# A change to a kernel

A Trainium2 kernel in raw Bass. Each change is traced through the code before it is run; then its result is given, and at the end why.

## The inputs

From the reference program:

~~~python
kernel_name = 'mk_adaln_d1_jaxref_r8_8db4d1'
~~~

The reference program's inputs, by name, type and shape:

~~~text
L0_attn_x: float32 [8, 512, 128]
L0_attn_qkv_w: float32 [384, 128]
L0_attn_qkv_b: float32 [384]
L0_attn_proj_w: float32 [128, 128]
L0_attn_proj_b: float32 [128]
L0_ffn_W_fc: float32 [512, 128]
L0_ffn_W_proj: float32 [128, 512]
L0_c: float32 [8, 128]
L0_wmod: float32 [128, 768]
~~~

## The kernel

This version passes the check below. Parts that the changes do not touch are left out, as marked.

~~~python
import numpy as np
import concourse.bass as bass
from concourse import mybir
from contextlib import ExitStack
F32 = mybir.dt.float32
BF16 = mybir.dt.bfloat16
ALU = mybir.AluOpType
ACT = mybir.ActivationFunctionType
AX = mybir.AxisListType
P = 128
NB, SEQ, D = 8, 512, 128
H, HD = 16, 8
NT = SEQ // P
NF = 4
NPART = 3
FR = NPART * NPART * HD
MR = 2
KX = FR + MR
SCALE = 1.0 / float(np.sqrt(HD))
EPS = 1e-5
MASKED = -1e30
C = 64
NC = SEQ // C
HALVES = 2 * NB
HP = 4
HH = 2 * HP
NP = H // 2
RING = 3
S_BANKS = []
for first in (0, 2):
    S_BANKS += [[(p, i, 0)] for i in (7, 6, 5, 4) for p in (first, first + 1)]
    S_BANKS += [[(first, 3, 0), (first + 1, 3, 256)]]
    S_BANKS += [[(first, 2, 0), (first + 1, 2, 192), (first, 0, 384), (first + 1, 0, 448)]]
S_BANKS += [[(p, 1, 128 * p) for p in range(HP)]]
S_SECOND = next(k for k, bank in enumerate(S_BANKS) if bank[0][0] >= 2)
NS = len(S_BANKS)
T_BANKS = [[(p, 0, 0)] for p in range(HP)]
T_BANKS += [[(p, 1, 0), (p, 7, 448)] for p in range(HP)]
T_BANKS += [[(p, 2, 0), (p, 6, 384)] for p in range(HP)]
T_BANKS += [[(p, 3, 0), (p, 5, 320)] for p in range(HP)]
T_BANKS += [[(p, 4, 0), (p + 1, 4, 256)] for p in (0, 2)]
NU = len(T_BANKS)
PLACE_OF = {(p, kb): (v, col) for v, bank in enumerate(T_BANKS) for p, kb, col in bank}
SLOTS = NU * HALVES
PER_BATCH = 2 * NU
S_LEAD = 31
PV_ORDER = (0, 1, 7, 2, 6, 3, 5, 4)
PV_AFTER = {9: (0, 1, 7), 13: (2, 6)}
PV_LATE = {0: (3, 5), 1: (4,)}
PV_USED = [1] * 4 + [3] * 4 + [5] * 4 + [7] * 4 + [8] * 2
NPV = len(PV_ORDER)
T1, QK, V_ = 0, 1, 3
PROJ, T2, FC, Y_ = 0, 1, 2, 6
SETUP_TASKS = 3
D_TASKS = 7
FEAT_DMAS = 1 + NPART
Q_STORES = NPART
A_AT = {-15: T1, -12: QK, -8: QK + 1, 0: V_}
D_AT = {16: PROJ, 25: T2, 27: FC, 29: FC + 1, 31: FC + 2, 33: FC + 3}
Y_AT = {36: 0, 37: 1, 38: 2, 39: 3}
M_AT = 14
D_LAST = {17: PROJ, 23: T2, 24: FC, 25: FC + 1, 26: FC + 2, 27: FC + 3}
Y_LAST = {30: 0, 31: 1, 32: 2, 33: 3}
def scores_ahead(u):
    return min(NS * HALVES, -(-(u + 1) * NS // NU) + S_LEAD)
def spike_thresholds(beta=0.9, threshold=1.0, steps=5):
    f = np.float32
    def count(bits):
        y = np.array([bits], np.uint32).view(f)[0]
        mem, n = f(0), 0
        for _ in range(steps):
            reset = f(1) if mem - f(threshold) > 0 else f(0)
            mem = f(beta) * mem + y - reset * f(threshold)
            n += bool(mem - f(threshold) > 0)
        return n
    found = []
    for k in range(1, steps + 1):
        low, high = 0, int(np.array([64.0], f).view(np.uint32)[0])
        while high - low > 1:
            mid = (low + high) // 2
            low, high = (mid, high) if count(mid) < k else (low, mid)
        found.append(float(np.array([low], np.uint32).view(f)[0]))
    return found
def reach(eng, sem, count):
    if count > 0:
        eng.wait_ge(sem, count)
def adaln_kernel(nc, x, wqk, bqk, wv, bv, wo, bo, wfc, wpr, ct, wmod, cosn, sinn, place, out):
    theta = spike_thresholds()
    x_t = x.rearrange("b (t p) d -> b p t d", p=P)
    out_t = out.rearrange("b (t p) d -> b p t d", p=P)
    q_scr = nc.dram_tensor("q_scr", (2, NPART, P, SEQ), BF16, kind="Internal").ap()
    k_scr = nc.dram_tensor("k_scr", (2, NPART, P, SEQ), BF16, kind="Internal").ap()
    r_scr = nc.dram_tensor("r_scr", (2, HH, SEQ), F32, kind="Internal").ap()
    g_scr = nc.dram_tensor("g_scr", (3 * NB, P), F32, kind="Internal").ap()
    with ExitStack() as ctx:
        def sb(name, shape, dt=F32):
            return ctx.enter_context(nc.sbuf_tensor(name, shape, dt))
        def pb(name):
            return ctx.enter_context(nc.psum_tensor(name, [P, 512], F32))
        def sem(name):
            return ctx.enter_context(nc.semaphore(name))
# ... lines 102 to 111 left out
        wmod_sb = sb("wmod_sb", [P, 6 * P])
        cos_sb = sb("cos_sb", [P, SEQ])
        sin_sb = sb("sin_sb", [P, SEQ])
        ident = sb("ident", [P, P])
        identb = sb("identb", [P, P], BF16)
        causal = sb("causal", [P, P], BF16)
        causal_t = sb("causal_t", [P, P], BF16)
        ones_row = sb("ones_row", [MR, SEQ], BF16)
        minus_half = sb("minus_half", [P, NT])
        silu_e = sb("silu_e", [P, NB])
        silu_r = sb("silu_r", [P, NB])
        silu_c = sb("silu_c", [P, NB])
        mod = sb("mod", [P, 6, NB])
        sign = sb("sign", [P, 2, NB])
        big = sb("big", [P, 2, NB])
        bo_all = sb("bo_all", [P, 1])
        gate = sb("gate", [P, 3, NB])
        gate_t = sb("gate_t", [3 * NB, P])
        rows = sb("rows", [P, 3, NB, P])
        xa = sb("xa", [P, 4, NT, D])
        st1 = sb("st1", [P, NT, 6])
        mv1 = sb("mv1", [P, NT, 2])
        ve1 = sb("ve1", [P, NT])
        rs1 = sb("rs1", [P, NT])
        xn1 = sb("xn1", [P, NT, D])
        hT = sb("hT", [P, SEQ])
        rot_c = sb("rot_c", [P, 2, SEQ])
        rot_s = sb("rot_s", [P, 2, SEQ])
        whole = sb("whole", [P, 2, SEQ])
        rest = sb("rest", [P, 2, SEQ])
        parts = sb("parts", [P, 2, NPART, SEQ], BF16)
        v32 = sb("v32", [P, 2, NC * NP, 32])
        qf = sb("qf", [P, RING, HH, SEQ], BF16)
        kf = sb("kf", [P, RING, HH, SEQ], BF16)
        negmax = sb("negmax", [P, 2, NC, HP])
        mparts = sb("mparts", [P, NC, MR, HP], BF16)
        mrow = sb("mrow", [MR * HP, 2 * SEQ], BF16)
        probs = sb("probs", [P, NU, SEQ])
        o_raw = sb("o_raw", [P, 2, SEQ])
        o_t = sb("o_t", [P, SEQ])
        den = sb("den", [64, 2, 64])
        rden_c = sb("rden_c", [64, 2, 64])
        rden = sb("rden", [P, SEQ])
        o_n = sb("o_n", [P, SEQ])
        wo_g = sb("wo_g", [P, 2, P])
        xr = sb("xr", [P, NT, D])
        x1 = sb("x1", [P, NT, D])
        st2 = sb("st2", [P, NT, 6])
        mv2 = sb("mv2", [P, NT, 2])
        ve2 = sb("ve2", [P, NT])
        rs2 = sb("rs2", [P, NT])
        xn2 = sb("xn2", [P, NT, D])
        h2T = sb("h2T", [P, SEQ])
        relu = sb("relu", [P, NF, SEQ])
        sq = sb("sq", [P, NF, SEQ])
        count = sb("count", [P, 2, SEQ])
        y_sb = count[:, 1, :].rearrange("p (t d) -> p t d", d=D)
        s_bank = [pb(f"s_bank{k}") for k in range(3)]
        t_bank = [pb(f"t_bank{k}") for k in range(2)]
        o_bank = pb("o_bank")
        a_bank = pb("a_bank")
        d_bank = pb("d_bank")
        m_bank = a_bank[:, :].bitcast(BF16)
        d_bank_t = d_bank[:, :].rearrange("p (t d) -> p t d", d=D)
        last_sums, last_rows = (s_bank[1], s_bank[2]), (t_bank[0], t_bank[1])
        last_hidden = [*s_bank, t_bank[0]]
        late_hidden = [*s_bank, a_bank]
        wqk_loaded = sem("wqk_loaded")
        rotary_loaded = sem("rotary_loaded")
        wv_loaded = sem("wv_loaded")
        w2_loaded = sem("w2_loaded")
        c_loaded = sem("c_loaded")
        const_step = sem("const_step")
        const_done = sem("const_done")
        ones_made = sem("ones_made")
        ones_placed = sem("ones_placed")
        v_cleared = sem("v_cleared")
        v_placed_ones = sem("v_placed_ones")
        mod_step = sem("mod_step")
        silu_exp = sem("silu_exp")
        gates_out = sem("gates_out")
        gates_stored = sem("gates_stored")
        rows_loaded = sem("rows_loaded")
        x_loaded = [sem(f"x_loaded{k}") for k in range(4)]
        stat_step = sem("stat_step")
        var1_done = sem("var1_done")
        eps1_done = sem("eps1_done")
        rs1_done = sem("rs1_done")
        xn1_done = sem("xn1_done")
        a_ready = sem("a_ready")
        a_free = sem("a_free")
        d_ready = sem("d_ready")
        d_free = sem("d_free")
        rotated = sem("rotated")
        whole_done = sem("whole_done")
        part0_done = sem("part0_done")
        rest_done = sem("rest_done")
        part1_done = sem("part1_done")
        split_done = sem("split_done")
        q_stored = sem("q_stored")
        k_stored = sem("k_stored")
        first_feat = sem("first_feat")
        feat = [sem(f"feat{k}") for k in range(RING)]
        maxrow = [sem("maxrow0"), sem("maxrow1")]
        s_ready = sem("s_ready")
        s_free = sem("s_free")
        mhigh_done = sem("mhigh_done")
        mparts_done = sem("mparts_done")
        m_ready = sem("m_ready")
        m_free = sem("m_free")
        t_ready = sem("t_ready")
        e_done = sem("e_done")
        v_placed = sem("v_placed")
        pv_done = sem("pv_done")
        o_free = sem("o_free")
        o_moved = [sem("o_moved0"), sem("o_moved1")]
        den_moved = [sem("den_moved0"), sem("den_moved1")]
        rden_done = sem("rden_done")
        rden_stored = sem("rden_stored")
        rden_spread = sem("rden_spread")
        on_done = sem("on_done")
        wo_gated = sem("wo_gated")
        xr_done = sem("xr_done")
        x1_done = sem("x1_done")
        stat2_step = sem("stat2_step")
        var2_done = sem("var2_done")
        eps2_done = sem("eps2_done")
        rs2_done = sem("rs2_done")
        xn2_done = sem("xn2_done")
        sq_done = sem("sq_done")
        count_step = sem("count_step")
        ffn_done = sem("ffn_done")
        y_done = sem("y_done")
        gathered = sem("gathered")
        last_rden = sem("last_rden")
        last_on = sem("last_on")
        last_sq = sem("last_sq")
        last_count = sem("last_count")
        last_ffn = sem("last_ffn")
        last_y = sem("last_y")
        stored = sem("stored")
        W2_LOADS, C_LOADS = 6, 2
        final = NB - 1
        block = ctx.enter_context(nc.Block())
        def before(b, task):
            return SETUP_TASKS + D_TASKS * b + task
        def freed(b, task):
            return 2 + (D_TASKS - 1) * b + task
        @block.sync
        def _(sp):
            for dst, src in ((ct_sb[:, :], ct), (wmod_sb[:, :], wmod)):
                sp.dma_start(dst, src).then_inc(c_loaded, 16)
            sp.dma_start(xa[:, 0], x_t[0]).then_inc(x_loaded[0], 16)
            for dst, src in ((wqk_sb[:, :], wqk), (bqk_sb[:, :], bqk)):
                sp.dma_start(dst, src).then_inc(wqk_loaded, 16)
            for dst, src in ((cos_sb[:, :], cosn), (sin_sb[:, :], sinn)):
                sp.dma_start(dst, src).then_inc(rotary_loaded, 16)
            sp.dma_start(wv_sb[:, :], wv).then_inc(wv_loaded, 16)
            sp.dma_start(xa[:, 1], x_t[1]).then_inc(x_loaded[1], 16)
            for dst, src in ((bo_sb[:, :], bo), (bv_sb[:, :], bv), (wo_sb[:, :], wo), (wfc_sb[:, :], wfc),
                             (wpr_sb[:, :, :], wpr), (place_sb[:, :, :], place)):
                sp.dma_start(dst, src).then_inc(w2_loaded, 16)
            def load_x(b):
                reach(sp, xr_done, b - 3)
                reach(sp, xn1_done, b - 3)
                sp.dma_start(xa[:, b % 4], x_t[b]).then_inc(x_loaded[b % 4], 16)
            def store_part(b, qk, j):
                done = (part0_done, part1_done, split_done)[j]
                sp.wait_ge(done, 2 * b + qk + 1)
                reach(sp, feat[(2 * b - 3) % RING], 16 * FEAT_DMAS * ((2 * b - 3) // RING + 1))
                scr, stored_parts = ((q_scr, q_stored), (k_scr, k_stored))[qk]
                sp.dma_start(scr[b % 2, j], parts[:, qk, j, :]).then_inc(stored_parts, 16)
            def spread(n, pairs=slice(0, HP), done=None):
                b, half = divmod(n, 2)
                own = slice(2 * pairs.start, 2 * pairs.stop)
                heads = slice(HH * half + own.start, HH * half + own.stop)
                many = own.stop - own.start
                done = done or feat[n % RING]
                sp.wait_ge(q_stored, 16 * Q_STORES * (b + 1))
                reach(sp, t_ready, NU * (n - RING + 1))
                q_rows = q_scr[b % 2].rearrange("i (d h) c -> (i d) h c", h=H)[:, heads]
                sp.dma_start(qf[0:FR, n % RING, own],
                             q_rows.unsqueeze(1).to_broadcast([NPART * HD, NPART, many, SEQ])).then_inc(done, 16)
                sp.wait_ge(k_stored, 16 * Q_STORES * (b + 1))
                k_rows = k_scr[b % 2].rearrange("j (d h) c -> d j h c", h=H)[:, :, heads]
                m = HD * NPART
                for i in range(NPART):
                    sp.dma_start(kf[m * i:m * (i + 1), n % RING, own], k_rows).then_inc(done, 16)
            def place_maxima(n):
                sp.wait_ge(m_free, n + 1)
                dst = qf[FR:KX, n % RING].rearrange("r (p a) c -> r p (a c)", a=2)
                sp.dma_start(dst, mrow[:, :]).then_inc(maxrow[n % 2], 16)
            def move_outputs(b, half):
                sp.wait_ge(o_free, 2 * b + half + 1)
                reach(sp, on_done, b)
                for j in range(HP):
                    sp.dma_start(den[16 * j:16 * (j + 1), half, :], o_raw[32 * j + 16:32 * j + 32:HD, half, :])\
                        .then_inc(den_moved[half], 16)
                for j in range(HP):
                    to = slice(64 * half + 16 * j, 64 * half + 16 * (j + 1))
                    sp.dma_start(o_t[to, :], o_raw[32 * j:32 * j + 16, half, :]).then_inc(o_moved[half], 16)
            def spread_reciprocals(b, half):
                sp.wait_ge(rden_done, 2 * b + half + 1)
                sp.dma_start(r_scr[half].rearrange("h (q c) -> (h q) c", c=64), rden_c[:, half, :])\
                    .then_inc(rden_stored, 16)
                sp.wait_ge(rden_stored, 16 * (2 * b + half + 1))
                sp.dma_start(rden[64 * half:64 * (half + 1), :],
                             r_scr[half].unsqueeze(1).to_broadcast([HH, HD, SEQ])).then_inc(rden_spread, 16)
            def store_out(b):
                sp.wait_ge(y_done, b + 1)
                sp.dma_start(out_t[b], y_sb).then_inc(stored, 16)
            sp.wait_ge(ones_made, 1)
            sp.dma_start(kf[FR:KX].rearrange("r s h c -> r (s h) c"),
                         ones_row[:, :].unsqueeze(1).to_broadcast([MR, RING * HH, SEQ])).then_inc(ones_placed, 16)
            for qk in range(2):
                for j in range(NPART):
                    store_part(0, qk, j)
            spread(0, slice(0, 2), first_feat)
            spread(0, slice(2, HP))
            spread(1)
            load_x(2)
            sp.wait_ge(gates_out, 1)
            sp.dma_start(g_scr, gate_t[:, :]).then_inc(gates_stored, 16)
            sp.wait_ge(gates_stored, 16)
            sp.dma_start(rows[:, :, :, :].rearrange("p w b f -> p (w b f)"),
                         g_scr.rearrange("r f -> (r f)").unsqueeze(0).to_broadcast([P, 3 * NB * P]))\
                .then_inc(rows_loaded, 16)
            for j in range(NPART):
                store_part(1, 0, j)
            place_maxima(0)
            for j in range(NPART - 1):
                store_part(1, 1, j)
            for b in range(NB):
                if b + 1 < NB:
                    store_part(b + 1, 1, 2)
                    spread(2 * b + 2)
                if b > 0:
                    move_outputs(b - 1, 1)
                    spread_reciprocals(b - 1, 1)
                if b + 3 < NB:
                    load_x(b + 3)
                place_maxima(2 * b + 1)
                if b + 1 < NB:
                    spread(2 * b + 3)
                if b > 1:
                    store_out(b - 2)
                move_outputs(b, 0)
                spread_reciprocals(b, 0)
                if b + 2 < NB:
                    for j in range(NPART):
                        store_part(b + 2, 0, j)
                    store_part(b + 2, 1, 0)
                if b + 1 < NB:
                    place_maxima(2 * b + 2)
                if b + 2 < NB:
                    store_part(b + 2, 1, 1)
            store_out(final - 1)
            for part in range(2):
                sp.wait_ge(last_y, part + 1)
                sp.dma_start(out_t[final, :, 2 * part:2 * part + 2], y_sb[:, 2 * part:2 * part + 2, :])\
                    .then_inc(stored, 16)
            sp.wait_ge(stored, 16 * (NB + 1))
        @block.tensor
        def _(pe):
            def by_halves(bank, cols, weights, data, start=True, stop=True):
                for a in range(2):
                    own = slice(C * a, C * (a + 1))
                    last = nc.tensor.matmul(bank[own, cols], weights[:, own], data, start=start, stop=stop)
                return last
            def scores_for_max(k):
                n, unit = divmod(k, NS)
                if k == 0:
                    pe.wait_ge(first_feat, 16 * FEAT_DMAS)
                elif unit == (0 if n else S_SECOND):
                    pe.wait_ge(feat[n % RING], 16 * FEAT_DMAS * (n // RING + 1))
                reach(pe, s_free, k - 2)
                bank, slot = s_bank[k % 3], n % RING
                blocks = S_BANKS[unit]
                for at, (p, i, col) in enumerate(blocks):
                    keys = C * (i + 1)
                    for a in range(2):
                        nc.tensor.matmul(bank[C * a:C * (a + 1), col:col + keys],
                                         qf[0:FR, slot, 2 * p + a, C * i:C * (i + 1)],
                                         kf[0:FR, slot, 2 * p + a, 0:keys], start=at == 0, stop=False)
                for at, (p, i, col) in enumerate(blocks):
                    end = col + C * (i + 1)
                    for a in range(2):
                        last = nc.tensor.matmul(bank[C * a:C * (a + 1), end - C:end], identb[:, C * a:C * (a + 1)],
                                                causal[:, C * a:C * (a + 1)], start=False, stop=at == len(blocks) - 1)
                last.then_inc(s_ready, 1)
            def transpose_maxima(n):
                pe.wait_ge(mparts_done, n + 1)
                reach(pe, m_free, n)
                if n % 2 == 0:
                    pe.wait_ge(a_free, 3 * min(n // 2 + 2, NB))
                else:
                    pe.wait_ge(v_placed, 2 * min((n - 1) // 2 + 2, NB))
                for i in range(NC):
                    to = m_bank[0:MR * HP, :].rearrange("m (a q) -> m a q", a=2)[:, :, C * i:C * (i + 1)]
                    last = nc.tensor.transpose(to, mparts[:, i].rearrange("p r h -> p (r h)"), identb[:, :])
                last.then_inc(m_ready, 1)
            def scores_for_exp(u):
                n, v = divmod(u, NU)
                if v == 0:
                    pe.wait_ge(maxrow[n % 2], 16 * (n // 2 + 1))
                reach(pe, e_done, u - 1)
                bank, slot = t_bank[u % 2], n % RING
                blocks = T_BANKS[v]
                for at, (p, kb, col) in enumerate(blocks):
                    w = SEQ - C * kb
                    for a in range(2):
                        nc.tensor.matmul(bank[C * a:C * (a + 1), col:col + w],
                                         kf[0:KX, slot, 2 * p + a, C * kb:C * (kb + 1)],
                                         qf[0:KX, slot, 2 * p + a, C * kb:SEQ], start=at == 0, stop=False)
                for at, (p, kb, col) in enumerate(blocks):
                    for a in range(2):
                        last = nc.tensor.matmul(bank[C * a:C * (a + 1), col:col + C], identb[:, C * a:C * (a + 1)],
                                                causal_t[:, C * a:C * (a + 1)], start=False, stop=at == len(blocks) - 1)
                last.then_inc(t_ready, 1)
            def probs_times_v(n, kb):
                b, half = divmod(n, 2)
                if kb == PV_ORDER[0]:
                    pe.wait_ge(v_placed, 2 * (b + 1))
                    reach(pe, o_free, n)
                pe.wait_ge(e_done, NU * n + PLACE_OF[HP - 1, kb][0] + 1)
                w = SEQ - C * kb
                for p in range(HP):
                    v, col = PLACE_OF[p, kb]
                    last = nc.tensor.matmul(o_bank[32 * p:32 * (p + 1), C * kb:SEQ],
                                            v32[:, b % 2, NP * kb + HP * half + p, :], probs[:, v, col:col + w],
                                            start=kb == PV_ORDER[0], stop=kb == PV_ORDER[-1])
                last.then_inc(pv_done, 1)
            def a_task(b, task):
                if task == T1:
                    reach(pe, m_free, 2 * (b - 1))
                    reach(pe, v_placed, 2 * b)
                    pe.wait_ge(xn1_done, b + 1)
                    for t in range(NT):
                        last = nc.tensor.transpose(a_bank[:, P * t:P * (t + 1)], xn1[:, t, :], ident[:, :])
                elif task < V_:
                    i = task - QK
                    alone = b == 0 and i == 1
                    if alone:
                        pe.wait_ge(d_free, 1)
                    else:
                        pe.wait_ge(a_free, 3 * b + task)
                    last = by_halves(d_bank if alone else a_bank, slice(0, SEQ), wqk_sb[:, P * i:P * (i + 1)],
                                     hT[:, :])
                else:
                    pe.wait_ge(a_free, 3 * b + (2 if b == 0 else 3))
                    reach(pe, m_free, 2 * b - 1)
                    for kb in range(NC):
                        for a in range(2):
                            last = nc.tensor.matmul(a_bank[C * a:C * (a + 1), C * kb:C * (kb + 1)],
                                                    hT[:, C * kb:C * (kb + 1)], wv_sb[:, C * a:C * (a + 1)],
                                                    start=True, stop=True)
                last.then_inc(a_ready, 1)
            def d_task(b, task, tokens=range(NT)):
                if task == PROJ:
                    pe.wait_ge(gates_out, 1)
# ... lines 472 to 501 left out
            def modulation():
                pe.wait_ge(c_loaded, 16 * C_LOADS)
                pe.wait_ge(mod_step, 3)
                for j in range(6):
                    last = nc.tensor.matmul(d_bank[:, NB * j:NB * (j + 1)], wmod_sb[:, P * j:P * (j + 1)],
                                            silu_c[:, :], start=True, stop=True)
                last.then_inc(d_ready, 1)
            def values_bias():
                pe.wait_ge(a_free, 3)
                pe.wait_ge(w2_loaded, 16 * W2_LOADS)
                nc.tensor.matmul(d_bank[:, 0:1], wo_sb[:, :], bv_sb[:, :], start=True, stop=True).then_inc(d_ready, 1)
            def gates_out_of_columns():
                pe.wait_ge(mod_step, 9)
                pe.wait_ge(d_free, 2)
                nc.tensor.transpose(d_bank[0:3 * NB, 0:P], gate[:, :, :].rearrange("p w b -> p (w b)"), ident[:, :])\
                    .then_inc(d_ready, 1)
# ... lines 518 to 539 left out
            for u in range(SLOTS):
# ... lines 541 to 547 left out
                if n > 0:
                    for kb in PV_LATE.get(v, ()):
                        probs_times_v(n - 1, kb)
                if v == M_AT and n + 1 < HALVES:
                    transpose_maxima(n + 1)
                if at in A_AT and b + 1 < NB:
                    a_task(b + 1, A_AT[at])
                if at - PER_BATCH in A_AT and b + 2 < NB:
                    a_task(b + 2, A_AT[at - PER_BATCH])
                steps, products = (D_LAST, Y_LAST) if b == final else (D_AT, {})
                if at in steps and b > 0:
                    d_task(b - 1, steps[at])
                if at in products:
                    d_task(b - 1, Y_, range(products[at], products[at] + 1))
                if at + PER_BATCH in Y_AT and b > 1:
                    d_task(b - 2, Y_, range(Y_AT[at + PER_BATCH], Y_AT[at + PER_BATCH] + 1))
            for kb in (3, 5, 4):
# ... lines 565 to 584 left out
            for i in range(NF):
                pe.wait_ge(last_sq, i + 1)
                for t, cols in enumerate(tokens):
                    last = by_halves(d_bank, cols, sq[:, i, cols], wpr_sb[:, i, :], i == 0 and t == 0,
                                     i == NF - 1 and t == NT - 1)
            last.then_inc(d_ready, 1)
        @block.scalar
        def _(act):
            def exponentials(u):
                n, v = divmod(u, NU)
                if n > 0:
                    act.wait_ge(pv_done, NPV * (n - 1) + PV_USED[v])
                act.wait_ge(t_ready, u + 1)
                nc.scalar.activation(probs[:, v, :], t_bank[u % 2][:, :], ACT.Exp, scale=SCALE).then_inc(e_done, 1)
            def maxima_out(n):
                act.wait_ge(m_ready, n + 1)
                if n > 0:
                    act.wait_ge(maxrow[(n - 1) % 2], 16 * ((n - 1) // 2 + 1))
                nc.scalar.copy(mrow[:, :], m_bank[0:MR * HP, :]).then_inc(m_free, 1)
            def modulate1(b):
                act.wait_ge(a_ready, 4 * b + T1 + 1)
                nc.scalar.activation(hT[:, :], a_bank[:, :], ACT.Identity, bias=mod[:, 0, b:b + 1],
                                     scale=mod[:, 1, b:b + 1]).then_inc(a_free, 1)
            def place_values(b):
                act.wait_ge(a_ready, 4 * b + V_ + 1)
                reach(act, pv_done, 2 * NPV * (b - 1))
                if b == 0:
                    act.wait_ge(v_placed_ones, 1)
                for a in range(2):
                    own = slice(C * a, C * (a + 1))
                    nc.scalar.copy(v32[own, b % 2, :, HD * a:HD * (a + 1)],
                                   a_bank[own, :].rearrange("k (g d) -> k g d", d=HD)).then_inc(v_placed, 1)
            def outputs(n):
                b, half = divmod(n, 2)
                act.wait_ge(pv_done, NPV * (n + 1))
                reach(act, o_moved[half], 16 * HP * b)
                reach(act, den_moved[half], 16 * HP * b)
                nc.scalar.copy(o_raw[:, half, :], o_bank[:, :]).then_inc(o_free, 1)
            def modulate2(b):
                act.wait_ge(d_ready, before(b, T2) + 1)
                nc.scalar.activation(h2T[:, :], d_bank[:, :], ACT.Identity, bias=mod[:, 3, b:b + 1],
                                     scale=mod[:, 4, b:b + 1]).then_inc(d_free, 1)
            def hidden(b, i):
                act.wait_ge(d_ready, before(b, FC + i) + 1)
                bank = late_hidden[i] if b == final - 1 else d_bank
                nc.scalar.activation(relu[:, i, :], bank[:, :], ACT.Relu).then_inc(d_free, 1)
            def square(b, i):
                act.wait_ge(d_free, freed(b, FC + i))
                act.wait_ge(d_ready, before(b, PROJ))
                nc.scalar.activation(sq[:, i, :], relu[:, i, :], ACT.Square).then_inc(sq_done, 1)
            def take_part(b, qk, j):
                reach(act, (q_stored, k_stored)[qk], 16 * Q_STORES * b)
                src, ready, done = ((whole, whole_done, part0_done), (rest, rest_done, part1_done))[j]
                act.wait_ge(ready, 2 * b + qk + 1)
                nc.scalar.copy(parts[:, qk, j, :], src[:, qk, :]).then_inc(done, 1)
# ... lines 640 to 654 left out
            TAKE_AT = {-8: (0, 0), -6: (0, 1), -4: (1, 0), -2: (1, 1)}
            RELU_AT = {28: 0, 30: 1, 32: 2, 34: 3}
            SQUARE_AT = {29: 0, 31: 1, 33: 2, 35: 3}
            RELU_LAST = {26: 0, 27: 1, 28: 2, 29: 3}
            SQUARE_LAST = {26: 0, 27: 1, 28: 2, 29: 3}
            for u in range(SLOTS):
                n, v = divmod(u, NU)
                b, at = divmod(u, PER_BATCH)
                if v == M_AT + 1 and n + 1 < HALVES:
                    maxima_out(n + 1)
                if v == 3 and n > 0:
                    outputs(n - 1)
                if at == 1 and b + 1 < NB:
                    place_values(b + 1)
                if at - PER_BATCH == -14 and b + 2 < NB:
                    modulate1(b + 2)
                if at == (24 if b == final else 26) and b > 0:
                    modulate2(b - 1)
                relus, squares = (RELU_LAST, SQUARE_LAST) if b == final else (RELU_AT, SQUARE_AT)
                if at in relus and b > 0:
                    hidden(b - 1, relus[at])
                exponentials(u)
                if at in squares and b > 0:
                    square(b - 1, squares[at])
                if at - PER_BATCH in TAKE_AT and b + 2 < NB:
                    take_part(b + 2, *TAKE_AT[at - PER_BATCH])
            outputs(HALVES - 1)
# ... lines 682 to 686 left out
        def _(dve):
            def maxima(k):
                n, unit = divmod(k, NS)
                if unit == 0:
                    reach(dve, mparts_done, n - 1)
                dve.wait_ge(s_ready, k + 1)
                bank, own = s_bank[k % 3], negmax[:, n % 2]
                blocks = S_BANKS[unit]
                for i in sorted({i for _, i, _ in blocks}):
                    same = [(p, col) for p, j, col in blocks if j == i]
# ... lines 697 to 700 left out
            def statistics(src, stats, step):
                for t in range(NT):
                    last = nc.vector.bn_stats(stats[:, t, :], src[:, t, :])
                last.then_inc(step, 1)
            def variances(b, stats, mv, step, var_done):
                dve.wait_ge(step, b + 1)
                for t in range(NT):
                    last = nc.vector.bn_aggr(mv[:, t, :], stats[:, t, :])
                last.then_inc(var_done, 1)
            def normalise(src, mv, rs, dst, done):
                for t in range(NT):
                    last = nc.vector.tensor_scalar(dst[:, t, :], src[:, t, :], mv[:, t, 0:1], rs[:, t:t + 1],
                                                   ALU.subtract, ALU.mult)
                last.then_inc(done, 1)
            def statistics1(b):
                dve.wait_ge(x_loaded[b % 4], 16 * (b // 4 + 1))
                statistics(xa[:, b % 4], st1, stat_step)
                variances(b, st1, mv1, stat_step, var1_done)
            def normalise1(b):
                dve.wait_ge(rs1_done, b + 1)
                reach(dve, a_ready, 4 * (b - 1) + T1 + 1)
                normalise(xa[:, b % 4], mv1, rs1, xn1, xn1_done)
            def rotary(b, qk, step, bank=a_bank):
                dve.wait_ge(a_ready, 4 * b + QK + qk + 1)
                reach(dve, whole_done, 2 * (b - 1) + qk + 1)
                to, of, dst, table = ((slice(0, P), slice(0, P), rot_c, cos_sb),
                                      (slice(0, 64), slice(64, P), rot_s, sin_sb),
                                      (slice(64, P), slice(0, 64), rot_s, sin_sb))[step]
                nc.vector.scalar_tensor_tensor(dst[to, qk, :], bank[of, :], bqk_sb[of, qk:qk + 1], table[of, :],
                                               ALU.add, ALU.mult).then_inc(rotated if step < 2 else a_free, 1)
            def reciprocals(b, half):
                dve.wait_ge(den_moved[half], 16 * HP * (b + 1))
                reach(dve, rden_stored, 16 * (2 * b + half - 1))
                nc.vector.reciprocal(rden_c[:, half, :], den[:, half, :]).then_inc(rden_done, 1)
            def residual1(b):
                dve.wait_ge(d_ready, before(b, PROJ) + 1)
                dve.wait_ge(xr_done, b + 1)
                reach(dve, y_done, b)
                nc.vector.tensor_tensor(x1[:, :, :], d_bank_t, xr[:, :, :], ALU.add).then_inc(x1_done, 1)
            def statistics2(b):
                dve.wait_ge(x1_done, b + 1)
                statistics(x1, st2, stat2_step)
                variances(b, st2, mv2, stat2_step, var2_done)
            def normalise2(b):
                dve.wait_ge(rs2_done, b + 1)
                normalise(x1, mv2, rs2, xn2, xn2_done)
            def spikes(b, i):
                if i == 0:
                    reach(dve, stored, 16 * b)
                    dve.wait_ge(d_ready, before(b, Y_) + 1)
                    nc.vector.tensor_scalar(count[:, 0, :], d_bank[:, :], theta[0], None, ALU.is_gt)\
                        .then_inc(count_step, 1)
                    return
                dve.wait_ge(count_step, 4 * b + i)
                nc.vector.scalar_tensor_tensor(count[:, i % 2, :], d_bank[:, :], theta[i],
                                               count[:, (i - 1) % 2, :], ALU.is_gt, ALU.add)\
                    .then_inc(count_step if i < 4 else d_free, 1)
            def gated_spikes(b):
                dve.wait_ge(d_free, freed(b, Y_))
                dve.wait_ge(rows_loaded, 16)
                nc.vector.scalar_tensor_tensor(
                    y_sb, count[:, 0, :].rearrange("p (t d) -> p t d", d=D), 0.2,
                    rows[:, 2, b:b + 1, :].to_broadcast([P, NT, D]), ALU.mult, ALU.mult).then_inc(ffn_done, 1)
            def silu():
                dve.wait_ge(silu_exp, 1)
                nc.vector.tensor_scalar_add(silu_r[:, :], silu_e[:, :], 1.0).then_inc(mod_step, 1)
                dve.wait_ge(mod_step, 1)
                nc.vector.reciprocal(silu_e[:, :], silu_r[:, :]).then_inc(mod_step, 1)
                dve.wait_ge(mod_step, 2)
                nc.vector.tensor_tensor(silu_c[:, :], ct_sb[:, :], silu_e[:, :], ALU.mult).then_inc(mod_step, 1)
            def modulation():
                dve.wait_ge(d_ready, 1)
                nc.vector.tensor_copy(mod[:, :, :].rearrange("p j b -> p (j b)"), d_bank[:, 0:6 * NB])\
                    .then_inc(d_free, 1)
                dve.wait_ge(d_free, 1)
                for j in (1, 4):
                    nc.vector.tensor_scalar_add(mod[:, j, :], mod[:, j, :], 1.0).then_inc(mod_step, 1)
            def gates():
                for n, j in enumerate((2, 5)):
                    nc.vector.tensor_scalar(sign[:, n, :], mod[:, j, :], 0.0, 2.0, ALU.is_ge, ALU.mult)
                    last = nc.vector.scalar_tensor_tensor(big[:, n, :], mod[:, j, :], -1.0, mod[:, j, :],
                                                          ALU.mult, ALU.max)
                last.then_inc(mod_step, 1)
                dve.wait_ge(mod_step, 6)
                nc.vector.tensor_scalar_max(big[:, :, :], big[:, :, :], 0.25).then_inc(mod_step, 1)
                dve.wait_ge(mod_step, 7)
                for n in range(2):
                    last = nc.vector.scalar_tensor_tensor(gate[:, 2 * n, :], sign[:, n, :], -1.0, big[:, n, :],
                                                          ALU.add, ALU.mult)
                last.then_inc(mod_step, 1)
                dve.wait_ge(d_ready, 2)
                dve.wait_ge(w2_loaded, 16 * W2_LOADS)
                nc.vector.tensor_tensor(bo_all[:, :], d_bank[:, 0:1], bo_sb[:, :], ALU.add).then_inc(d_free, 1)
                dve.wait_ge(mod_step, 8)
                dve.wait_ge(d_free, 2)
                nc.vector.tensor_scalar(gate[:, 1, :], gate[:, 0, :], bo_all[:, 0:1], None, ALU.mult)\
                    .then_inc(mod_step, 1)
            def first_k_parts():
                dve.wait_ge(a_free, 3)
                dve.wait_ge(whole_done, 1)
                nc.vector.tensor_tensor(whole[:, 1, :], rot_c[:, 1, :], rot_s[:, 1, :], ALU.add)\
                    .then_inc(whole_done, 1)
                dve.wait_ge(whole_done, 2)
                dve.wait_ge(part0_done, 1)
                nc.vector.tensor_copy(parts[:, 1, 0, :], whole[:, 1, :]).then_inc(part0_done, 1)
                dve.wait_ge(part0_done, 2)
                dve.wait_ge(rest_done, 1)
                nc.vector.tensor_tensor(rest[:, 1, :], whole[:, 1, :], parts[:, 1, 0, :], ALU.subtract)\
                    .then_inc(rest_done, 1)
                dve.wait_ge(rest_done, 2)
                dve.wait_ge(part1_done, 1)
                nc.vector.tensor_copy(parts[:, 1, 1, :], rest[:, 1, :]).then_inc(part1_done, 1)
                dve.wait_ge(part1_done, 2)
                dve.wait_ge(split_done, 1)
                nc.vector.tensor_tensor(parts[:, 1, 2, :], rest[:, 1, :], parts[:, 1, 1, :], ALU.subtract)\
                    .then_inc(split_done, 1)
            silu()
            statistics1(0)
            modulation()
            normalise1(0)
            dve.wait_ge(wqk_loaded, 16 * 2)
            dve.wait_ge(rotary_loaded, 16 * 2)
            for step in range(3):
                rotary(0, 0, step)
            for step in range(3):
                rotary(0, 1, step, bank=d_bank)
            first_k_parts()
            statistics1(1)
            normalise1(1)
            gates()
            for step in range(3):
                rotary(1, 0, step)
            for k in range(7):
                maxima(k)
            for step in range(3):
                rotary(1, 1, step)
            for k in range(7, scores_ahead(-1)):
                maxima(k)
            ROTARY_AT = {-11: (0, 0), -10: (0, 1), -9: (0, 2), -7: (1, 0), -6: (1, 1), -5: (1, 2)}
            SPIKES_AT = {41: 0, 42: 1, 44: 2, 45: 3, 47: 4}
            for u in range(SLOTS):
                b, at = divmod(u, PER_BATCH)
                if b + 2 < NB:
                    if at - PER_BATCH == -23:
                        statistics1(b + 2)
                    if at - PER_BATCH == -19:
                        normalise1(b + 2)
                    if at - PER_BATCH in ROTARY_AT:
                        rotary(b + 2, *ROTARY_AT[at - PER_BATCH])
                if at == NU + 7:
                    reciprocals(b, 0)
                if b > 0:
                    if at == (6 if b == final else 7):
                        reciprocals(b - 1, 1)
                    if at == 18:
                        residual1(b - 1)
                    if at == (19 if b == final else 20):
                        statistics2(b - 1)
                    if at == (20 if b == final else 23):
                        normalise2(b - 1)
                if b > 1:
                    if at + PER_BATCH in SPIKES_AT:
                        spikes(b - 2, SPIKES_AT[at + PER_BATCH])
                    if at + PER_BATCH == 48:
                        gated_spikes(b - 2)
                for k in range(scores_ahead(u - 1), scores_ahead(u)):
                    maxima(k)
            for i in range(5):
                spikes(final - 1, i)
            gated_spikes(final - 1)
            rows_2 = slice(64, P)
            dve.wait_ge(on_done, final)
            dve.wait_ge(d_ready, before(final - 1, PROJ) + 1)
            def last_reciprocals(t):
                dve.wait_ge(gathered, 2 * (t // 2) + 1)
                nc.vector.reciprocal(rden[rows_2, P * t:P * (t + 1)],
                                     last_sums[t // 2][rows_2, P * (t % 2):P * (t % 2 + 1)])\
                    .then_inc(last_rden, 1)
            def last_normalised(t):
                dve.wait_ge(gathered, 2 * (t // 2) + 2)
                dve.wait_ge(last_rden, t + 1)
                cols = slice(P * t, P * (t + 1))
                nc.vector.tensor_tensor(o_n[rows_2, cols], last_rows[t // 2][rows_2, P * (t % 2):P * (t % 2 + 1)],
                                        rden[rows_2, cols], ALU.mult).then_inc(last_on, 1)
            last_reciprocals(0)
            for t in range(1, NT):
                last_reciprocals(t)
                last_normalised(t - 1)
            last_normalised(NT - 1)
            residual1(final)
            statistics2(final)
            normalise2(final)
            dve.wait_ge(d_ready, before(final, PROJ))
# ... lines 894 to 899 left out
            for part in range(2):
# ... lines 901 to 909 left out
                nc.vector.scalar_tensor_tensor(
                    y_sb[:, t2, :], count[:, 0, cols].rearrange("p (t d) -> p t d", d=D), 0.2,
                    rows[:, 2, final:NB, :].to_broadcast([P, 2, D]), ALU.mult, ALU.mult).then_inc(last_ffn, 1)
                dve.wait_ge(last_ffn, part + 1)
                nc.vector.tensor_tensor(y_sb[:, t2, :], y_sb[:, t2, :], x1[:, t2, :], ALU.add).then_inc(last_y, 1)
        @block.gpsimd
        def _(pool):
            def split_maxima(n):
                pool.wait_ge(s_free, NS * (n + 1))
                reach(pool, m_ready, n)
                nc.gpsimd.tensor_copy(mparts[:, :, 0, :], negmax[:, n % 2]).then_inc(mhigh_done, 1)
                pool.wait_ge(mhigh_done, n + 1)
                nc.gpsimd.tensor_tensor(mparts[:, :, 1, :], negmax[:, n % 2], mparts[:, :, 0, :],
                                        ALU.subtract).then_inc(mparts_done, 1)
            def inverse_deviation(b, mv, ve, rs, var_done, eps_done, done):
                pool.wait_ge(var_done, b + 1)
                nc.gpsimd.tensor_scalar(ve[:, :], mv[:, :, 1], EPS, 1.0, ALU.add, ALU.mult).then_inc(eps_done, 1)
                pool.wait_ge(eps_done, b + 1)
                nc.gpsimd.tensor_tensor(rs[:, :], ve[:, :], minus_half[:, :], ALU.pow).then_inc(done, 1)
            def deviation1(b):
                reach(pool, xn1_done, b)
                inverse_deviation(b, mv1, ve1, rs1, var1_done, eps1_done, rs1_done)
            def deviation2(b):
                reach(pool, xn2_done, b)
                inverse_deviation(b, mv2, ve2, rs2, var2_done, eps2_done, rs2_done)
            def rotary_sum(b, qk):
                pool.wait_ge(a_free, 3 * b + QK + qk + 1)
                nc.gpsimd.tensor_tensor(whole[:, qk, :], rot_c[:, qk, :], rot_s[:, qk, :], ALU.add)\
                    .then_inc(whole_done, 1)
            def left(b, qk, j):
                if j == 1:
                    pool.wait_ge(part0_done, 2 * b + qk + 1)
                    nc.gpsimd.tensor_tensor(rest[:, qk, :], whole[:, qk, :], parts[:, qk, 0, :], ALU.subtract)\
                        .then_inc(rest_done, 1)
                else:
                    pool.wait_ge(part1_done, 2 * b + qk + 1)
                    nc.gpsimd.tensor_tensor(parts[:, qk, 2, :], rest[:, qk, :], parts[:, qk, 1, :],
                                            ALU.subtract).then_inc(split_done, 1)
            def residual_in(b):
                pool.wait_ge(x_loaded[b % 4], 16 * (b // 4 + 1))
                reach(pool, x1_done, b)
                nc.gpsimd.tensor_tensor(xr[:, :, :], xa[:, b % 4], rows[:, 1, b:b + 1, :].to_broadcast([P, NT, D]),
                                        ALU.add).then_inc(xr_done, 1)
            def gate_projection(b):
                if b > 1:
                    pool.wait_ge(d_ready, before(b - 2, PROJ) + 1)
                nc.gpsimd.tensor_tensor(wo_g[:, b % 2, :], wo_sb[:, :], rows[:, 0, b, :], ALU.mult)\
                    .then_inc(wo_gated, 1)
            def normalise_outputs(b):
                for half in range(2):
                    pool.wait_ge(o_moved[half], 16 * HP * (b + 1))
                pool.wait_ge(rden_spread, 32 * (b + 1))
                if b > 0:
                    pool.wait_ge(d_ready, before(b - 1, PROJ) + 1)
                nc.gpsimd.tensor_tensor(o_n[:, :], o_t[:, :], rden[:, :], ALU.mult).then_inc(on_done, 1)
            def residual_out(b):
                pool.wait_ge(ffn_done, b + 1)
                nc.gpsimd.tensor_tensor(y_sb, y_sb, x1[:, :, :], ALU.add).then_inc(y_done, 1)
# ... lines 968 to 1032 left out
def kernel(L0_attn_x, L0_attn_qkv_w, L0_attn_qkv_b, L0_attn_proj_w, L0_attn_proj_b, L0_ffn_W_fc,
# ... lines 1034 to 1067 left out
    }
    nc = bacc.Bacc("TRN2", target_bir_lowering=False, num_devices=1)
    args = [nc.dram_tensor(f"in_{name}", v.shape, F32, kind="ExternalInput").ap() for name, v in arrays.items()]
    args.append(nc.dram_tensor("out_y", (NB, SEQ, D), F32, kind="ExternalOutput").ap())
# ... lines 1072 to 1075 left out
~~~

## The check

Each version is built for the chip and then run in the instruction-level simulator with its race detector on. The run must end, and the outputs must be finite and agree with the reference within bounds. A version can fail by a data race, a semaphore race, a deadlock, NaN or inf, wrong values, a read of memory that it has not written, or a refusal by the build. The simulator fills memory that was never written with NaN and refuses most reads of bytes that still belong to an earlier tile.

## Change 1, to the kernel above

~~~diff
--- before.py
+++ after.py
@@ -15,7 +15,8 @@
 NPART = 3
 FR = NPART * NPART * HD
 MR = 2
-KX = FR + MR
+KX = 128
+KS = KX - MR
 SCALE = 1.0 / float(np.sqrt(HD))
 EPS = 1e-5
 MASKED = -1e30
@@ -185,6 +186,8 @@
         const_done = sem("const_done")
         ones_made = sem("ones_made")
         ones_placed = sem("ones_placed")
+        zeros_made = sem("zeros_made")
+        zeros_placed = sem("zeros_placed")
         v_cleared = sem("v_cleared")
         v_placed_ones = sem("v_placed_ones")
         mod_step = sem("mod_step")
@@ -299,7 +302,7 @@
                     sp.dma_start(kf[m * i:m * (i + 1), n % RING, own], k_rows).then_inc(done, 16)
             def place_maxima(n):
                 sp.wait_ge(m_free, n + 1)
-                dst = qf[FR:KX, n % RING].rearrange("r (p a) c -> r p (a c)", a=2)
+                dst = qf[KS:KX, n % RING].rearrange("r (p a) c -> r p (a c)", a=2)
                 sp.dma_start(dst, mrow[:, :]).then_inc(maxrow[n % 2], 16)
             def move_outputs(b, half):
                 sp.wait_ge(o_free, 2 * b + half + 1)
@@ -320,8 +323,15 @@
             def store_out(b):
                 sp.wait_ge(y_done, b + 1)
                 sp.dma_start(out_t[b], y_sb).then_inc(stored, 16)
+            def place_zeros(slot):
+                zeros = probs[0:KS - FR, 0, 0:SEQ // 2].bitcast(BF16)
+                for features in (qf, kf):
+                    sp.dma_start(features[FR:KS, slot], zeros.unsqueeze(1).to_broadcast([KS - FR, HH, SEQ]))\
+                        .then_inc(zeros_placed, 16)
+            sp.wait_ge(zeros_made, 1)
+            place_zeros(0)
             sp.wait_ge(ones_made, 1)
-            sp.dma_start(kf[FR:KX].rearrange("r s h c -> r (s h) c"),
+            sp.dma_start(kf[KS:KX].rearrange("r s h c -> r (s h) c"),
                          ones_row[:, :].unsqueeze(1).to_broadcast([MR, RING * HH, SEQ])).then_inc(ones_placed, 16)
             for qk in range(2):
                 for j in range(NPART):
@@ -329,6 +339,8 @@
             spread(0, slice(0, 2), first_feat)
             spread(0, slice(2, HP))
             spread(1)
+            for slot in range(1, RING):
+                place_zeros(slot)
             load_x(2)
             sp.wait_ge(gates_out, 1)
             sp.dma_start(g_scr, gate_t[:, :]).then_inc(gates_stored, 16)
@@ -384,6 +396,8 @@
                     pe.wait_ge(first_feat, 16 * FEAT_DMAS)
                 elif unit == (0 if n else S_SECOND):
                     pe.wait_ge(feat[n % RING], 16 * FEAT_DMAS * (n // RING + 1))
+                if unit == 0 and n < RING:
+                    pe.wait_ge(zeros_placed, 32 * (n + 1))
                 reach(pe, s_free, k - 2)
                 bank, slot = s_bank[k % 3], n % RING
                 blocks = S_BANKS[unit]
@@ -391,8 +405,8 @@
                     keys = C * (i + 1)
                     for a in range(2):
                         nc.tensor.matmul(bank[C * a:C * (a + 1), col:col + keys],
-                                         qf[0:FR, slot, 2 * p + a, C * i:C * (i + 1)],
-                                         kf[0:FR, slot, 2 * p + a, 0:keys], start=at == 0, stop=False)
+                                         qf[0:KS, slot, 2 * p + a, C * i:C * (i + 1)],
+                                         kf[0:KS, slot, 2 * p + a, 0:keys], start=at == 0, stop=False)
                 for at, (p, i, col) in enumerate(blocks):
                     end = col + C * (i + 1)
                     for a in range(2):
@@ -814,6 +828,7 @@
                 dve.wait_ge(split_done, 1)
                 nc.vector.tensor_tensor(parts[:, 1, 2, :], rest[:, 1, :], parts[:, 1, 1, :], ALU.subtract)\
                     .then_inc(split_done, 1)
+            nc.vector.memset(probs[0:64, 0, 0:SEQ // 2], 0.0).then_inc(zeros_made, 1)
             silu()
             statistics1(0)
             modulation()
~~~

### Trace

1. The diff, hunk by hunk.
- `KX` goes from 74 to 128; new `KS = 126`. `FR` stays 3·3·8 = 72.
- New semaphores `zeros_made`, `zeros_placed`.
- `place_maxima` writes `qf[126:128, n % RING]` instead of `qf[72:74]`.
- New `place_zeros(slot)`: two DMAs from a bf16 view of `probs[0:54, 0, 0:256]` into `qf[72:126, slot]` and `kf[72:126, slot]`, each +16 on `zeros_placed`. `place_zeros(0)` follows a wait on `zeros_made`. The ones go to `kf[126:128]`.
- `place_zeros(1)` and `place_zeros(2)` follow `spread(1)`.
- `scores_for_max` waits `zeros_placed >= 32 * (n + 1)` at `unit == 0`, `n < 3`.
- Its matmuls read rows `0:126`; `scores_for_exp` reads `0:KX`, now `0:128`.
- VectorE first runs `memset(probs[0:64, 0, 0:256], 0.0)`, +1 on `zeros_made`.

2. Shapes and legality. `probs[0:54, 0, 0:256]` is 256 fp32 per partition; as bf16 that is 512 = `SEQ` elements. Broadcast to `[54, 8, 512]` it matches `features[72:126, slot]`, which is 54 × `HH` = 8 × 512. Both sides are bf16, so no cast is asked of the sync queue. Only the source repeats. The Trainium skill, "DMA: Bandwidth & Descriptors", allows a repeating source and forbids a destination named twice; each destination element appears once here. `qf` and `kf` are already `[P, RING, HH, SEQ]`, so no SBUF grows. Contractions of 126 and 128 rows from partition 0 fit the 128-row array. No operand here points to a refusal.

3. Row coverage and values. Rows 0..71 come from `spread` (`qf[0:FR]`, and `kf[m*i:m*(i+1)]` with m = 24, i = 0..2). Rows 72..125 come from `place_zeros` in slots 0, 1, 2. Rows 126..127 come from `place_maxima` for `qf` and the ones DMA for `kf`, the latter over all `RING * HH` = 24 slices. All 128 rows have a writer. The zero rows add 0·0 to each score, and the maxima rows still meet the ones rows, so the sums are unchanged. Source before first read: the memset covers partitions 0..63 ⊇ 0..53 and columns 0..255, and `sp.wait_ge(zeros_made, 1)` precedes all six DMAs on the sync queue.

4. The increments of `zeros_placed`. The sync queue issues, in order:
- D1 `qf` slot 0, D2 `kf` slot 0, total 32;
- the ones DMA, six `store_part(0, …)`, two `spread(0, …)`, `spread(1)`;
- D3 `qf` slot 1, D4 `kf` slot 1, D5 `qf` slot 2, D6 `kf` slot 2, total 96.

Between D3 and D6 stands no wait: `for slot in range(1, RING): place_zeros(slot)`, and `place_zeros` holds none. No line of the sync block waits on `zeros_placed` at all.

5. The waits. `S_BANKS` has 2·(8 + 1 + 1) + 1 = 21 units, so `NS` = 21; `NU` = 4·4 + 2 = 18, agreeing with the 18 entries of `PV_USED`. `unit == 0` falls at k = 0, 21, 42 for n = 0, 1, 2, with thresholds 32, 64, 96. At k = 63, n = 3, the wait is skipped, and the last half, n = 15 in slot 0, rereads zeros that nothing rewrites.

6. k = 42, threshold 96: only all six DMAs reach it. Slot 2 is covered.

7. k = 21, threshold 64. Can 64 be reached without D3 and D4 complete? D1 and D2 give 32; the other 32 may come from any of D3..D6. The Trainium skill, "DMA: Bandwidth & Descriptors", states that completion is not first-in-first-out per issuing engine, that a DMA from the sync queue uses k engines with k dividing the slowest dimension, that the sequencer adds 16 − k at once without waiting for data, and that DMAs in flight on one semaphore can fill each other's count. With 54 partitions, k = 9, so each DMA adds 7 at issue. After D3..D6 are issued the count is 32 + 28 = 60 with no byte landed; four engine completions out of 36 reach 64.

8. Does another wait at k = 21 cover D3 and D4? `pe.wait_ge(feat[1], 64)` is met by the four DMAs of `spread(1)`, issued before D3. `reach(pe, s_free, 19)` counts `maxima`, which follow earlier score banks only. Neither implies D3 or D4. The matmuls then read `qf[0:126, 1]` and `kf[0:126, 1]`. `scores_ahead(-1)` = 31, so k = 21 is in the opening run of scores. The wait at 64 can be met by different increments: a semaphore race, and behind it an unordered read of rows 72..125 of slot 1.

9. k = 0, threshold 32. D1 and D2 are issued long before D3, but no sync line waits on `zeros_placed` before D3..D6 are issued: the sync waits in between are on `ones_made`, the part semaphores, `q_stored` and `k_stored`. TensorE first waits `first_feat >= 64`, from `spread(0, slice(0, 2), first_feat)`, a different semaphore. Meanwhile the sync queue passes `spread(1)` on waits already met (`reach(sp, t_ready, 18·(−1))` is skipped) and issues D3..D6. So later increments are unordered with the wait at 32 too; in time D1 and D2 have probably landed. This is the same class of fault, met earlier in TensorE's stream.

10. The borrowed source. `exponentials(0)` overwrites `probs[:, 0, :]`. Are D3..D6 finished reading? It waits `t_ready >= 1`, from `scores_for_exp(0)`, which waits `maxrow[0] >= 16`. The lead covers `scores_ahead(0)` = ⌈21/18⌉ + 31 = 33 units, k ≤ 32, so TensorE has passed at most the wait at 64; k = 42 enters near u = 9 (⌈210/18⌉ + 31 = 43). The wait at 96 therefore comes after the overwrite. `maxrow[0]` belongs to a later DMA on the same queue, which step 7 shows orders nothing. This is a possible data race on `probs`, and it lies after the waits of steps 8 and 9. The TensorE prologue, lines 518 to 547, is left out, so the exact placement of `scores_for_exp(0)` is not traced.

11. Deadlock. `zeros_made` comes from VectorE's first instruction, which has no wait; `silu()` after it touches other tiles. D3..D6 depend only on waits that batch 0's projections meet, which need no score. Every new wait can be satisfied.

12. Weighing. Build, coverage, values and progress hold. The shared `zeros_placed` has waits at 32 and 64 while up to six DMAs may be in flight on it; that ambiguity exists on every schedule and is met at k = 0 or k = 21. The unordered reads of slot 1 follow from it, and the overwrite of `probs[:, 0, :]` comes later. The forecast is a semaphore race on `zeros_placed`, with a data race as second choice.

Verdict before the run: it fails with a semaphore race (chance of passing: 5 in 100).

### Result

The version failed with a semaphore race.

~~~text
SemaphoreRace: SP (I-102) increments semaphore 110:zeros_placed from 32 to 48 and is not ordered after PE (I-658)'s wait for it >= 32, which can be met by SP (I-68) (incremented it to 16), SP (I-69) (incremented it to 32) and also by SP (I-69) (incremented it to 32) and this update: on hardware the wait may pass after either.
~~~

## Trying a fix

Step 9 found this: I-68 and I-69 are D1 and D2, I-102 is D3 raising `zeros_placed` from 32 to 48, and I-658 is TensorE's k = 0 wait. Each slot needs its own count. Step 10's unguarded overwrite of `probs` needs a ScalarE wait too.

~~~diff
--- before.py
+++ after.py
@@ -188,5 +188,5 @@
         ones_placed = sem("ones_placed")
         zeros_made = sem("zeros_made")
-        zeros_placed = sem("zeros_placed")
+        zeros_placed = [sem(f"zeros_placed{k}") for k in range(RING)]
         v_cleared = sem("v_cleared")
         v_placed_ones = sem("v_placed_ones")
@@ -328,5 +328,5 @@
                 for features in (qf, kf):
                     sp.dma_start(features[FR:KS, slot], zeros.unsqueeze(1).to_broadcast([KS - FR, HH, SEQ]))\
-                        .then_inc(zeros_placed, 16)
+                        .then_inc(zeros_placed[slot], 16)
             sp.wait_ge(zeros_made, 1)
             place_zeros(0)
@@ -398,5 +398,5 @@
                     pe.wait_ge(feat[n % RING], 16 * FEAT_DMAS * (n // RING + 1))
                 if unit == 0 and n < RING:
-                    pe.wait_ge(zeros_placed, 32 * (n + 1))
+                    pe.wait_ge(zeros_placed[n], 32)
                 reach(pe, s_free, k - 2)
                 bank, slot = s_bank[k % 3], n % RING
@@ -609,4 +609,7 @@
                 if n > 0:
                     act.wait_ge(pv_done, NPV * (n - 1) + PV_USED[v])
+                if u == 0:
+                    for slot in range(RING):
+                        act.wait_ge(zeros_placed[slot], 32)
                 act.wait_ge(t_ready, u + 1)
                 nc.scalar.activation(probs[:, v, :], t_bank[u % 2][:, :], ACT.Exp, scale=SCALE).then_inc(e_done, 1)
~~~

Each semaphore now receives two increments of 16 in all, so a wait for 32 needs both DMAs of its slot and nothing later can meet it. ScalarE overwrites the zeros only after all six reads. No cycle arises: `place_zeros` precedes `place_maxima(0)`, which `exponentials(0)` already depends on. Two more semaphores should fit. The remaining risk is a fault in the left-out lines that the first message hid. Chance of passing: 88 in 100.

The patched version passed the check.

The pass bears out per-slot counts, which cure the race. The try's "needs a ScalarE wait too" goes too far: after it has issued all six reads, the sync queue waits on `gates_stored`, before `place_maxima(0)`. That DMA's 24 rows give 12 engines, likely covering the 9 that read `probs`. The added waits then order more than needed, and `exponentials(0)` is tied to every slot. The patched version was not run on a chip.

## Why change 1 failed

A wait proves its own DMAs complete only if no other increment can supply its count. The Trainium skill, "DMA: Bandwidth & Descriptors", asks for one semaphore per in-flight slot, because engines finish independently. Before the change no zeros were placed in `qf` and `kf`, and the `feat` ring, with `first_feat` split off, already counted the feature loads that way. A chip is exposed too: at the wait for 64 no printed line orders D3 and D4 first, so the matmuls could read rows 72..125 of slot 1 before they are zeroed (not run).

The trace in hindsight. Step 9 decided it; step 7 gave the right mechanism at the wait for 64, which the message does not name. Step 10 is too strong: it says that a later DMA on the same queue orders nothing. Within one queue of one DMA engine a later write comes after an earlier read; across engines nothing is ordered. Step 10 also passed over `sp.wait_ge(gates_stored, 16)`, which stands between `place_zeros(2)` and `place_maxima(0)`. If the gate store runs on the lowest 12 engines, its completion puts the reads of `probs` on the lowest 9 before `maxrow[0]`, and so before `exponentials(0)`. The patched version adds waits there, so its pass does not test that race. The result also settles step 12's open choice between k = 0 and k = 21: k = 0 came first.

To carry over. When several DMAs share a semaphore and a wait takes a cumulative count, check each threshold below the total: if a later DMA's increment is ordered neither after the wait nor after the increments that the wait counts, the wait is ambiguous. One semaphore per slot, waited at its full count, closes it.
